# Seeding the output-store semaphores from the Vector engine, with shifted waits and an extra store wait before the odd batch is normalised

A Trainium2 kernel in raw Bass, reviewed for correctness before it was run.

## The reference

~~~python
import numpy as np
import jax
import jax.numpy as jnp
def _softmax(x, axis=-1):
    return jax.nn.softmax(x, axis=axis)
def _gelu(x):
    return jax.nn.gelu(x, approximate=True)
def _silu(x):
    return jax.nn.silu(x)
def _sigmoid(x):
    return jax.nn.sigmoid(x)
def _layernorm(x, axis=-1, eps=1e-05):
    m = jnp.mean(x, axis=axis, keepdims=True)
    v = jnp.var(x, axis=axis, keepdims=True)
    return (x - m) / jnp.sqrt(v + eps)
def _scatter_add(tgt, idx, src, axis=0):
    return tgt.at[idx].add(src)
def _segment_sum(src, seg, n):
    return jax.ops.segment_sum(src, seg, n)
kernel_name = 'mk_prb_d1_jaxref_r4_c64dc7'
def setup_inputs(seed: int=0):
    np.random.seed(seed)
    _w = jnp.asarray
    def _L0_attn_setup():
        import jax, jax.numpy as jnp
        import numpy as np
        DIM = 256
        EPS = 1e-05
        def _layernorm(x, w, b):
            mu = jnp.mean(x, axis=-1, keepdims=True)
            var = jnp.mean(jnp.square(x - mu), axis=-1, keepdims=True)
            return (x - mu) * jax.lax.rsqrt(var + EPS) * w + b
        key = jax.random.key(seed)
        ks = jax.random.split(key, 7)
        C = DIM
        x = jax.random.normal(ks[0], (4, 1024, C), dtype=jnp.float32)
        norm_w = jnp.ones((C,), dtype=jnp.float32)
        norm_b = jnp.zeros((C,), dtype=jnp.float32)
        s = 1.0 / np.sqrt(C)
        qkv_w = jax.random.uniform(ks[1], (3 * C, C), dtype=jnp.float32, minval=-s, maxval=s)
        qkv_b = jax.random.uniform(ks[2], (3 * C,), dtype=jnp.float32, minval=-s, maxval=s)
        proj_w = jax.random.uniform(ks[3], (C, C), dtype=jnp.float32, minval=-s, maxval=s)
        proj_b = jax.random.uniform(ks[4], (C,), dtype=jnp.float32, minval=-s, maxval=s)
        return {'x': x, 'norm_w': norm_w, 'norm_b': norm_b, 'qkv_w': qkv_w, 'qkv_b': qkv_b, 'proj_w': proj_w, 'proj_b': proj_b}
    _L0_attn_in = _L0_attn_setup()
    def _L0_ffn_setup():
        import jax, jax.numpy as jnp
        import numpy as np
        B, S, D, H, E = (8, 512, 256, 1024, 16)
        key = jax.random.key(seed)
        ks = jax.random.split(key, 4)
        sd = 1.0 / np.sqrt(D).astype(np.float32)
        sh = 1.0 / np.sqrt(H).astype(np.float32)
        return {'x': jax.random.normal(ks[0], (B, S, D), jnp.float32), 'Wg': jax.random.normal(ks[1], (D, E), jnp.float32) * sd, 'bg': jnp.zeros((E,), jnp.float32), 'W1': jax.random.normal(ks[2], (E, D, H), jnp.float32) * sd, 'b1': jnp.zeros((E, H), jnp.float32), 'W2': jax.random.normal(ks[3], (E, H, D), jnp.float32) * sh, 'b2': jnp.zeros((E, D), jnp.float32)}
    _L0_ffn_in = _L0_ffn_setup()
    _d = {'L0_attn_x': _L0_attn_in['x'], 'L0_attn_norm_w': _L0_attn_in['norm_w'], 'L0_attn_norm_b': _L0_attn_in['norm_b'], 'L0_attn_qkv_w': _L0_attn_in['qkv_w'], 'L0_attn_qkv_b': _L0_attn_in['qkv_b'], 'L0_attn_proj_w': _L0_attn_in['proj_w'], 'L0_attn_proj_b': _L0_attn_in['proj_b'], 'L0_ffn_Wg': _L0_ffn_in['Wg'], 'L0_ffn_bg': _L0_ffn_in['bg'], 'L0_ffn_W1': _L0_ffn_in['W1'], 'L0_ffn_b1': _L0_ffn_in['b1'], 'L0_ffn_W2': _L0_ffn_in['W2'], 'L0_ffn_b2': _L0_ffn_in['b2']}
    _x0 = _d['L0_attn_x']
    _d['L0_attn_x'] = jax.random.normal(jax.random.fold_in(jax.random.key(seed), 1), (4, 2048, 256), dtype=_x0.dtype)
    del _x0
    return _d
def reference(L0_attn_x, L0_attn_norm_w, L0_attn_norm_b, L0_attn_qkv_w, L0_attn_qkv_b, L0_attn_proj_w, L0_attn_proj_b, L0_ffn_Wg, L0_ffn_bg, L0_ffn_W1, L0_ffn_b1, L0_ffn_W2, L0_ffn_b2):
    def _L0_attn_ref(x, norm_w, norm_b, qkv_w, qkv_b, proj_w, proj_b):
        import jax, jax.numpy as jnp
        import numpy as np
        DIM = 256
        EPS = 1e-05
        def _layernorm(x, w, b):
            mu = jnp.mean(x, axis=-1, keepdims=True)
            var = jnp.mean(jnp.square(x - mu), axis=-1, keepdims=True)
            return (x - mu) * jax.lax.rsqrt(var + EPS) * w + b
        B, T, C = x.shape
        residual = x
        h = _layernorm(x, norm_w, norm_b)
        qkv = jnp.einsum('btc,oc->bto', h, qkv_w) + qkv_b
        q, k, v = (qkv[..., :C], qkv[..., C:2 * C], qkv[..., 2 * C:])
        attn = jnp.einsum('btc,bsc->bts', q, k) / jnp.sqrt(jnp.float32(C))
        o = jnp.einsum('bts,bsc->btc', attn, v)
        o = jnp.einsum('btc,oc->bto', o, proj_w) + proj_b
        return residual + o
    def _L0_ffn_ref(x, Wg, bg, W1, b1, W2, b2):
        import jax, jax.numpy as jnp
        import numpy as np
        B, S, D, H, E = (8, 512, 256, 1024, 16)
        d = x.shape[-1]
        xf = x.reshape(-1, d)
        n_tok = xf.shape[0]
        n_exp = Wg.shape[1]
        cap = -(-n_tok // n_exp)
        score = jax.nn.softmax(xf @ Wg + bg, axis=-1)
        gate = jnp.max(score, axis=-1)
        idx = jnp.argmax(score, axis=-1)
        onehot = jax.nn.one_hot(idx, n_exp, dtype=jnp.int32)
        pos = jnp.sum((jnp.cumsum(onehot, axis=0) - 1) * onehot, axis=-1)
        keep = pos < cap
        safe_pos = jnp.where(keep, pos, cap - 1)
        buf = jnp.zeros((n_exp, cap, d), x.dtype).at[idx, safe_pos].add(jnp.where(keep[:, None], xf, 0.0))
        h = jax.nn.relu(jnp.einsum('ecd,edh->ech', buf, W1) + b1[:, None, :])
        y = jnp.einsum('ech,ehd->ecd', h, W2) + b2[:, None, :]
        out = y[idx, safe_pos] * gate[:, None]
        out = jnp.where(keep[:, None], out, 0.0)
        return out.reshape(x.shape)
    x = L0_attn_x
    xn = _layernorm(x, axis=-1)
    x = x + _L0_attn_ref(xn, L0_attn_norm_w, L0_attn_norm_b, L0_attn_qkv_w, L0_attn_qkv_b, L0_attn_proj_w, L0_attn_proj_b) + _L0_ffn_ref(xn, L0_ffn_Wg, L0_ffn_bg, L0_ffn_W1, L0_ffn_b1, L0_ffn_W2, L0_ffn_b2)
    return x
_drawn_inputs = setup_inputs
def setup_inputs(seed=0):
    import zlib
    import numpy as np
    out = dict(_drawn_inputs(seed))
    spreads = {'L0_attn_norm_w': (1.0, 0.2),
     'L0_attn_norm_b': (0.0, 0.1),
     'L0_ffn_bg': (0.0, 0.8),
     'L0_ffn_b1': (0.0, 0.8),
     'L0_ffn_b2': (0.0, 2.0)}
    factors = {'L0_attn_proj_b': 50.537, 'L0_ffn_Wg': 6.164, 'L0_ffn_W1': 7.359, 'L0_ffn_W2': 6.08}
    for name, (base, spread) in spreads.items():
        noise = np.random.default_rng([zlib.crc32(name.encode()), seed]).standard_normal(out[name].shape)
        drawn = base * np.exp(spread * noise) if base else spread * noise
        out[name] = jnp.asarray(drawn.astype(out[name].dtype))
    for name, factor in factors.items():
        out[name] = (out[name] * factor).astype(out[name].dtype)
    return out
~~~

## The kernel before

This version passed the check below.

Parts that the change does not touch are left out, as marked.

~~~python
from contextlib import ExitStack
import concourse.bass as bass
from concourse import mybir
from concourse.alu_op_type import AluOpType as ALU
ACT = mybir.ActivationFunctionType
F32 = mybir.dt.float32
F32R = mybir.dt.float32r
U32 = mybir.dt.uint32
AX = mybir.AxisListType.X
P = 128
NB = 4
T = 2048
C = 256
KC = C // P
J = T // P
PAIRS = J // 2
E = 16
H = 1024
HC = H // P
NTOK = NB * T
CAP = -(-NTOK // E)
S = CAP // P
EPS = 1e-5
ZW = C + 2
SKIP = 2.0 * NTOK
PIECES = 4
HALVES = (slice(0, J // 2), slice(J // 2, J))
WARM_UP = 20
META = 4
def program(nc, x, norm_w, norm_b, qkv_w, qkv_b, proj_w, proj_b, Wg, bg, W1, b1, W2, b2, out):
    table = nc.dram_tensor("slot_records", (E * CAP, META), F32).ap()
# ... lines 32 to 35 left out
    with ExitStack() as ctx:
        def sb(name, shape, dt=F32, stack=None):
            return (stack or ctx).enter_context(nc.sbuf_tensor(name, shape, dt))
        def sem(name):
            return ctx.enter_context(nc.semaphore(name))
        def two(name, shape, dt=F32, stack=None):
            return [sb(f"{name}{q}", shape, dt, stack) for q in range(2)]
        bank = [ctx.enter_context(nc.psum_tensor(f"bank{n}", [P, 512], F32)) for n in range(8)]
# ... lines 44 to 53 left out
        rev = sb("rev", [P, E])
        token1 = sb("token1", [P, NB * J])
        wqkv = sb("wqkv", [P, 6, ZW])
        wp = sb("wp", [P, KC, C])
# ... lines 58 to 63 left out
        AT = sb("AT", [P, KC, C + 1])
# ... lines 65 to 73 left out
        G = sb("G", [P, KC, C + 1])
        Tm = sb("Tm", [P, KC, C])
        Tlast = sb("Tlast", [P, C])
        M = two("M", [P, KC, C])
# ... lines 78 to 81 left out
        st = sb("st", [P, J, 6])
        s1 = sb("s1", [P, 8, J])
        stds = two("stds", [P, 2, J])
        var2 = two("var2", [P, 2, J])
# ... lines 86 to 90 left out
        L = sb("L", [P, J, E])
        D = sb("D", [P, J, E])
# ... lines 93 to 169 left out
        o_summed = sem("o_summed")
        o_stored = [sem(f"o_stored{q}") for q in range(2)]
        rec_loaded = sem("rec_loaded")
        ids_ready = sem("ids_ready")
# ... lines 174 to 195 left out
        def _(sp):
# ... lines 197 to 221 left out
            load_bias(1, 1)
            for b in range(NB):
                for h in range(2):
                    sp.wait_ge(o_summed, PAIRS * b + PAIRS // 2 * (h + 1) + 1)
                    sp.dma_start(ob[b, :, HALVES[h], :], osb[b % 2][:, HALVES[h], :]).then_inc(o_stored[b % 2], 16)
                    if b + 2 < NB:
                        sp.wait_ge(meta_scattered[b % 2], 16 * J * (b // 2 + 1))
                        load_x(b + 2, h)
# ... lines 230 to 240 left out
        def _(pool):
# ... lines 242 to 245 left out
            nc.gpsimd.memset(z[1][:, :, C:ZW], 1.0).then_inc(consts_made, 1)
            nc.gpsimd.iota(rev[:], pattern=[[-1, E]], base=E, channel_multiplier=0,
                           allow_small_or_imprecise_dtypes=True).then_inc(consts_made, 1)
            nc.gpsimd.iota(token1[:], pattern=[[T, NB], [1, J]], base=1, channel_multiplier=J,
                           allow_small_or_imprecise_dtypes=True).then_inc(consts_made, 1)
            pool.wait_ge(consts_made, 7)
            nc.gpsimd.affine_select(out=ident[:], in_=ones[:], compare_op=ALU.is_equal, fill=0.0, base=0,
                                    pattern=[[-1, P]], channel_multiplier=1).then_inc(consts_made, 1)
            nc.gpsimd.affine_select(out=tri[:], in_=ones[:], compare_op=ALU.is_gt, fill=0.0, base=0,
                                    pattern=[[1, P]], channel_multiplier=-1).then_inc(consts_made, 1)
            nc.gpsimd.memset(scan_mask[:, :, 0:1], 0.0).then_inc(consts_made, 1)
            pool.wait_ge(table_zeroed, 16)
            for b in range(NB):
                pool.wait_ge(meta_ready, b + 1)
                for j in range(J):
                    nc.gpsimd.indirect_dma_start(
                        out=table, out_offset=bass.IndirectOffsetOnAxis(ap=dst[b % 2][:, j:j + 1], axis=0),
                        in_=meta[b % 2][:, j, :], in_offset=None, bounds_check=E * CAP - 1,
                        oob_is_err=False).then_inc(meta_scattered[b % 2], 16)
            for q in range(2):
                nc.gpsimd.memset(xg[q][:], 0.0).then_inc(idx_copied, 1)
            pool.wait_ge(rec_loaded, 16)
            slots = rec[:].rearrange("p (n m) -> p n m", m=META)
            nc.gpsimd.tensor_scalar(idf[:, 0, :], slots[:, :, 0], 0.0, SKIP, ALU.is_equal, ALU.mult).then_inc(ids_ready, 1)
            nc.gpsimd.tensor_scalar(idf[:, 1, :], slots[:, :, 0], 1.0, None, ALU.subtract).then_inc(ids_ready, 1)
            pool.wait_ge(ids_ready, 2)
            nc.gpsimd.tensor_tensor(idf[:, 2, :], idf[:, 0, :], idf[:, 1, :], ALU.add).then_inc(ids_ready, 1)
            pool.wait_ge(ids_ready, 3)
            nc.gpsimd.tensor_copy(ids[:], idf[:, 2, :]).then_inc(ids_ready, 1)
            pool.wait_ge(ids_ready, 4)
            copied = [2]
            passed = [0]
            def wait_for(semaphore, value, gates=0):
                pool.wait_ge(gate_passed, gates + passed[0])
                pool.wait_ge(semaphore, value)
                nc.gpsimd.tensor_tensor(gate[:], ones[:, 0:2], ones[:, 0:2], ALU.add).then_inc(gate_passed, 1)
                passed[0] += 1
            def take_index(to, e, base, gates):
                copied[0] += 1
                nc.gpsimd.tensor_copy(to[:], ids[:, bass.ds(e * S, S)]).then_inc(idx_copied, 1)
                wait_for(idx_copied, base + copied[0], gates)
            def gather_x(e, q, base=0, gates=0):
                take_index(idx_x[q], e, base, gates)
                for s in range(S):
                    nc.gpsimd.indirect_dma_start(
                        out=xg[q][:, s, :], out_offset=None, in_=xrows,
                        in_offset=bass.IndirectOffsetOnAxis(ap=idx_x[q][:, s:s + 1], axis=0),
                        bounds_check=NTOK - 1, oob_is_err=False).then_inc(xg_loaded[q], 16)
            def gather_res(e, q, base=0, gates=0):
                take_index(idx_o[q], e, base, gates)
                for s in range(S):
                    nc.gpsimd.indirect_dma_start(
                        out=res[q][:, s, :], out_offset=None, in_=orows,
                        in_offset=bass.IndirectOffsetOnAxis(ap=idx_o[q][:, s:s + 1], axis=0),
                        bounds_check=NTOK - 1, oob_is_err=False).then_inc(res_loaded[q], 16)
            def scatter(q):
                for s in range(S):
                    nc.gpsimd.indirect_dma_start(
                        out=orows, out_offset=bass.IndirectOffsetOnAxis(ap=idx_o[q][:, s:s + 1], axis=0),
                        in_=res[q][:, s, :], in_offset=None, bounds_check=NTOK - 1,
                        oob_is_err=False).then_inc(res_stored[q], 16)
            gather_x(0, 0)
            gather_x(1, 1)
            pool.wait_ge(o_summed, NB * PAIRS + 1)
            for q in range(2):
                pool.wait_ge(o_stored[q], NB // 2 * 32)
            for q in range(2):
                nc.gpsimd.memset(res[q][:], 0.0).then_inc(idx_copied, 1)
            copied[0] += 2
            for q in range(2):
                gather_res(q, q)
            with pool.Fori(0, E // 2 - 1) as i:
                base, gates = 4 * i, 10 * i
                for q in range(2):
                    e = 2 * i + q
                    wait_for(xn_ready, e + 1, gates)
                    gather_x(e + 2, q, base, gates)
                    wait_for(res_ready, e + 1, gates)
                    scatter(q)
                    wait_for(res_stored[q], S * 16 * (i + 1), gates)
                    gather_res(e + 2, q, base, gates)
            for q in range(2):
                pool.wait_ge(res_ready, E - 1 + q)
                scatter(q)
        @block.tensor
        def _(pe):
            mm = nc.tensor.matmul
            pe.wait_ge(consts_made, 10)
            for _ in range(WARM_UP):
                mm(bank[7][:, 0:P], tri[:], ones[:], start=True, stop=True)
            pe.wait_ge(proj_w_loaded, 16)
            for oc in range(KC):
                for c in range(KC):
                    nc.tensor.transpose(bank[0][:, (oc * KC + c) * P:(oc * KC + c + 1) * P],
                                        wp[:, c, oc * P:(oc + 1) * P], ident[:])
            pe.wait_ge(b1_loaded, 16)
            nc.tensor.transpose(bank[1][:, 0:P], b1rows[:], ident[:]).then_inc(setup_pe, 1)
            pe.wait_ge(setup_dve, 1)
            for kc in range(KC):
                for oc in range(KC):
                    mm(bank[2 + kc][:, 0:C + 1], wqkv[:, KC + oc, kc * P:(kc + 1) * P], wqkv[:, oc, 0:C + 1],
                       start=(oc == 0), stop=(oc == KC - 1))
            for mc in range(KC):
                for oc in range(KC):
                    mm(bank[4][:, mc:mc + 1], wqkv[:, oc, mc * P:(mc + 1) * P], wqkv[:, KC + oc, C:C + 1],
                       start=(oc == 0), stop=(oc == KC - 1))
            for oc in range(KC):
                mm(bank[4][:, KC:KC + 1], wqkv[:, oc, C:C + 1].to_broadcast([P, P]), wqkv[:, KC + oc, C:C + 1],
                   start=(oc == 0), stop=(oc == KC - 1))
            pe.wait_ge(setup_act, 3)
            for kc in range(KC):
                for oc in range(KC):
                    mm(bank[5][:, kc * C:(kc + 1) * C], wqkv[:, 2 * KC + oc, kc * P:(kc + 1) * P], wpT[:, oc, :],
                       start=(oc == 0), stop=(oc == KC - 1))
            for oc in range(KC):
                last = mm(bank[6][:, 0:C], wqkv[:, 2 * KC + oc, C:C + 1].to_broadcast([P, P]), wpT[:, oc, :],
                          start=(oc == 0), stop=(oc == KC - 1))
            last.then_inc(setup_pe, 1)
            pe.wait_ge(setup_act, 10)
            pe.wait_ge(router_w_loaded, 48)
            def transposes(q, k):
                for u in range(2):
                    for c in range(KC):
                        last = nc.tensor.transpose(tr_ps[k % 2][:, (c * 2 + u) * P:(c * 2 + u + 1) * P],
                                                   z[q][:, 2 * k + u, c * P:(c + 1) * P], ident[:])
                last.then_inc(tr_done, 1)
            def gram(q, k):
                for u in range(2):
                    j = 2 * k + u
                    for c in range(KC):
                        last = mm(g_ps[c][:, c * P:C + 1], z[q][:, j, c * P:(c + 1) * P], z[q][:, j, c * P:C + 1],
# ... lines 377 to 414 left out
            def out_pair(b, q, k):
# ... lines 416 to 423 left out
                last.then_inc(o_done, 1)
            with pe.Fori(0, NB // 2) as i:
                for q in range(2):
                    b = 2 * i + q
# ... lines 428 to 475 left out
            def expert(i, q, last_one=False):
# ... lines 477 to 491 left out
                for s in range(S):
# ... lines 493 to 502 left out
                    if s % 2 == 1:
                        last.then_inc(y_done, 1)
            pe.wait_ge(o_summed, NB * PAIRS + 1)
            xn_transposes(0, 0)
            with pe.Fori(0, E // 2 - 1) as i:
# ... lines 508 to 512 left out
        def _(act):
            act.wait_ge(consts_made, 10)
            nc.scalar.activation(root1[:], ones[:, 0:1], ACT.Sqrt)
            nc.scalar.activation(ones_r[:], ones[0:2, :], ACT.Copy).then_inc(setup_act, 1)
            act.wait_ge(setup_pe, 1)
            nc.scalar.activation(wpT[:].rearrange("p a c -> p (a c)"), bank[0][:], ACT.Copy).then_inc(setup_act, 1)
            nc.scalar.activation(b1T[:], bank[1][:, 0:P], ACT.Copy).then_inc(setup_act, 1)
            def roots(q, n, js):
                act.wait_ge(var_ready, n)
                nc.scalar.activation(stds[q][:, :, js], var2[q][:, :, js], ACT.Sqrt).then_inc(std_ready, 1)
            roots(0, 1, HALVES[0])
            act.wait_ge(setup_pe, 2)
            scale = float(C) ** -0.5
            for kc in range(KC):
                nc.scalar.activation(AT[:, kc, :], bank[2 + kc][:, 0:C + 1], ACT.Copy, scale=scale).then_inc(setup_act, 1)
            nc.scalar.activation(Acol[:], bank[4][:, 0:KC], ACT.Copy, scale=scale).then_inc(setup_act, 1)
            nc.scalar.activation(Alast[:], bank[4][:, KC:KC + 1], ACT.Copy, scale=scale).then_inc(setup_act, 1)
            nc.scalar.activation(Bsum[:], bank[6][:, 0:C], ACT.Copy, scale=float(T)).then_inc(setup_act, 1)
            nc.scalar.activation(Blast[:], bank[6][:, 0:C], ACT.Copy).then_inc(setup_act, 1)
            nc.scalar.activation(Bm[:].rearrange("p k c -> p (k c)"), bank[5][:], ACT.Copy).then_inc(setup_act, 1)
            def add_xn(q, k):
                for u in range(2):
                    j = 2 * k + u
                    last = nc.scalar.activation(xs[q][:, j, :], xs[q][:, j, :], ACT.Identity,
                                                bias=nmr[q][:, j:j + 1], scale=rp1[q][:, j:j + 1])
                last.then_inc(xr_ready, 1)
            def save_zT(q, b, k):
                act.wait_ge(tr_done, PAIRS * b + k + 1)
                nc.scalar.activation(zT[q][:, :, 2 * k * P:(2 * k + 2) * P],
                                     tr_ps[k % 2][:].rearrange("p (c t) -> p c t", c=KC), ACT.Copy).then_inc(zT_ready, 1)
            def exps(b):
                act.wait_ge(shifted_ready, b + 1)
                nc.scalar.activation(Ex[:], D[:], ACT.Exp).then_inc(exp_ready, 1)
            with act.Fori(0, NB // 2) as i:
                nc.scalar.activation(root1[:], ones[:, 0:1], ACT.Sqrt)
                for k in range(PAIRS):
                    if k == 2:
                        roots(0, 3 * i + 2, HALVES[1])
                    if k == 5:
                        roots(1, 3 * i + 3, slice(0, J))
                    save_zT(0, 2 * i, k)
                for k in range(PAIRS):
                    save_zT(1, 2 * i + 1, k)
                    if k == 0:
                        act.wait_ge(factors_ready, 3 * i + 2)
                        act.wait_ge(z_ready[0], PAIRS * i + PAIRS)
                    add_xn(0, k)
                    if k == 2:
                        exps(2 * i)
                exps(2 * i + 1)
                act.wait_ge(factors_ready, 3 * i + 3)
                act.wait_ge(z_ready[1], PAIRS * i + PAIRS)
                for k in range(PAIRS):
                    add_xn(1, k)
                with act.If(i < NB // 2 - 1):
                    roots(0, 3 * i + 4, HALVES[0])
            for q in range(2):
                act.wait_ge(meta_scattered[q], NB // 2 * J * 16)
            act.dma_start(rec[:].rearrange("p (e m) -> p e m", e=E),
                          table.rearrange("(e p s) m -> p e (s m)", e=E, s=S)).then_inc(rec_loaded, 16)
            def round_weights(e, q, pieces):
                for n in pieces:
                    raw, hi, _ = weight_piece(q, n)
                    if n % 2 == 0:
                        act.wait_ge(w1_loaded if n == 0 else w2_loaded, 16 * e + 16)
                    nc.scalar.activation(hi, raw, ACT.Copy).then_inc(w_hi_ready, 1)
            def round_xnT(e):
                for c in range(KC):
                    act.wait_ge(xt_done, 2 * e + c + 1)
                    nc.scalar.activation(xnT_hi[:, c, :], xt_ps[c][:], ACT.Copy).then_inc(xnT_hi_ready, 1)
            def hidden(e):
                for n in range(HC):
                    act.wait_ge(h_done, HC * e + n + 1)
                    act.wait_ge(h_lo_ready, HC * e + n + 1)
                    bias = b1T[:, bass.ds(e * HC + n, 1)]
                    nc.scalar.activation(relu[n % 2][:], h_ps[n % 4][:], ACT.Relu, bias=bias)
                    nc.scalar.activation(hT_hi[:, n, :], h_ps[n % 4][:], ACT.Relu, bias=bias).then_inc(h_hi_ready, 1)
            round_weights(0, 0, range(PIECES))
            round_xnT(0)
            for q in range(2):
                act.wait_ge(o_stored[q], NB // 2 * 32)
            with act.Fori(0, E // 2 - 1) as i:
                for q in range(2):
                    hidden(2 * i + q)
                    round_xnT(2 * i + q + 1)
                    round_weights(2 * i + q + 1, 1 - q, range(PIECES))
            hidden(E - 2)
            round_xnT(E - 1)
            round_weights(E - 1, 1, range(PIECES))
            hidden(E - 1)
        @block.vector
        def _(dve):
            v = nc.vector
            at = [0]
            start = [0]
            chain = [dve_chain]
            def link(op):
                op.then_inc(chain[0], 1)
                at[0] += 1
                dve.wait_ge(chain[0], start[0] + at[0])
            dve.wait_ge(fold_w_loaded, 64)
            for o in range(6):
                link(v.tensor_tensor_reduce(L[:].rearrange("p j e -> p (j e)"), wqkv[:, o, 0:C], nb_[:], 1.0, 0.0,
                                            ALU.mult, ALU.add, dots[:, o:o + 1]))
            v.tensor_tensor(wqkv[:, :, 0:C], wqkv[:, :, 0:C], nw[:].rearrange("p (a c) -> p a c", a=1).to_broadcast([P, 6, C]),
                            ALU.mult)
            link(v.memset(wqkv[:, :, C:ZW], 0.0))
            v.memset(total[0][:], 0.0)
            v.tensor_tensor(wqkv[:, :, C], dots[:], qkvb[:], ALU.add).then_inc(setup_dve, 1)
            v.memset(s1[:, 6, :], 0.0).then_inc(g_saved, 1)
            v.memset(s1[:, 7, :], 0.0).then_inc(o_summed, 1)
            dve.wait_ge(consts_made, 10)
            dve.wait_ge(router_w_loaded, 48)
            def stats(i, q, h):
                dve.wait_ge(x_loaded[q][h], 16 * i + 16)
                for j in range(h * J // 2, (h + 1) * J // 2):
                    last = v.bn_stats(st[:, j, :], xs[q][:, j, :])
                link(last)
            def variances(q, js):
                me, mo, ve, vo = st[:, js, 1], st[:, js, 4], st[:, js, 2], st[:, js, 5]
                v.tensor_tensor(s1[:, 0, js], me, mo, ALU.add)
                v.tensor_tensor(s1[:, 1, js], me, mo, ALU.subtract)
                link(v.tensor_tensor(s1[:, 2, js], ve, vo, ALU.add))
                v.tensor_scalar(mean[q][:, js], s1[:, 0, js], 0.5, None, ALU.mult)
                v.tensor_tensor(s1[:, 3, js], s1[:, 1, js], s1[:, 1, js], ALU.mult)
                link(v.tensor_scalar(s1[:, 4, js], s1[:, 2, js], 1.0 / C, None, ALU.mult))
                link(v.scalar_tensor_tensor(s1[:, 5, js], s1[:, 3, js], 0.25, s1[:, 4, js], ALU.mult, ALU.add))
                link(v.tensor_scalar(var2[q][:, 0, js], s1[:, 5, js], EPS, None, ALU.add))
                v.scalar_tensor_tensor(var2[q][:, 1, js], var2[q][:, 0, js], EPS, s1[:, 5, js],
                                       ALU.mult, ALU.add).then_inc(var_ready, 1)
            def scales(q, n, js):
                dve.wait_ge(std_ready, n)
                link(v.reciprocal(rstd[q][:, :, js], stds[q][:, :, js]))
            def normalise(q, js):
                for j in range(js.start, js.stop):
                    last = v.tensor_scalar(z[q][:, j, 0:C], xs[q][:, j, :], mean[q][:, j:j + 1],
                                           rstd[q][:, 1, j:j + 1], ALU.subtract, ALU.mult)
                    if j % 2 == 1:
                        last.then_inc(z_ready[q], 1)
            def factors(q, js):
                v.tensor_tensor(s2[q][:, js], stds[q][:, 1, js], rstd[q][:, 0, js], ALU.mult)
                v.tensor_scalar(rp1[q][:, js], rstd[q][:, 0, js], 1.0, None, ALU.add)
                v.scalar_tensor_tensor(nmr[q][:, js], mean[q][:, js], -1.0, rstd[q][:, 0, js],
                                       ALU.mult, ALU.mult).then_inc(factors_ready, 1)
            def over_e(ap):
                return ap.rearrange("p (j a) -> p j a", a=1).to_broadcast([P, J, E])
            def over_j(ap):
                return ap.rearrange("p (a e) -> p a e", a=1).to_broadcast([P, J, E])
            def route_1(b, q, n):
                dve.wait_ge(logits_done, b + 1)
                dve.wait_ge(factors_ready, n)
                link(v.tensor_tensor(key[:], lg_ps[q][:, 0:J * E].rearrange("p (j e) -> p j e", e=E), over_e(s2[q][:]), ALU.mult))
                link(v.tensor_tensor(L[:], key[:], over_j(bgb[:]), ALU.add))
                link(v.tensor_reduce(r1[:, 0, :], L[:], AX, ALU.max))
                v.tensor_tensor(D[:], L[:], over_e(r1[:, 0, :]), ALU.subtract).then_inc(shifted_ready, 1)
                dve.wait_ge(shifted_ready, b + 1)
                link(v.scalar_tensor_tensor(key[:], D[:], 0.0, over_j(rev[:]), ALU.is_ge, ALU.mult))
                link(v.tensor_reduce(r1[:, 1, :], key[:], AX, ALU.max))
                link(v.tensor_tensor(onehot[:].rearrange("p e j -> p j e"), over_j(rev[:]), over_e(r1[:, 1, :]), ALU.is_equal))
                v.tensor_tensor_scan(count[:].rearrange("p e j -> p (e j)"), scan_mask[:].rearrange("p e j -> p (e j)"),
                                     onehot[:].rearrange("p e j -> p (e j)"), 0.0, ALU.mult, ALU.add).then_inc(count_ready, 1)
                dve.wait_ge(count_ready, b + 1)
                v.tensor_scalar(r1[:, 2, :], r1[:, 1, :], -float(CAP), float(E * CAP - 1), ALU.mult, ALU.add)
                link(v.tensor_tensor(total[1 - q][:], total[q][:], count[:, :, J - 1], ALU.add))
            def route_2(b, q):
                dve.wait_ge(prefix_done, b + 1)
                link(v.tensor_tensor(posm[:], count[:], lg_ps[q][:, J * E:J * E + E].rearrange("p (e a) -> p e a", a=1).to_broadcast([P, E, J]), ALU.add))
                link(v.tensor_tensor(key[:].rearrange("p j e -> p e j"), posm[:], onehot[:], ALU.mult))
                link(v.tensor_reduce(r1[:, 3, :], key[:], AX, ALU.add))
                v.tensor_tensor(r1[:, 4, :], r1[:, 3, :], r1[:, 2, :], ALU.add)
                link(v.tensor_scalar(r1[:, 5, :], r1[:, 3, :], float(CAP), SKIP, ALU.is_gt, ALU.mult))
                v.tensor_tensor(dst[q][:], r1[:, 4, :], r1[:, 5, :], ALU.add)
                v.tensor_copy(meta[q][:, :, 0], token1[:, bass.ds(b * J, J)])
                v.tensor_copy(meta[q][:, :, 1], mean[q][:])
                v.tensor_copy(meta[q][:, :, 2], rstd[q][:, 0, :])
                dve.wait_ge(exp_ready, b + 1)
                link(v.tensor_reduce(r1[:, 6, :], Ex[:], AX, ALU.add))
                v.reciprocal(meta[q][:, :, 3], r1[:, 6, :]).then_inc(meta_ready, 1)
            def save_gram(b):
                dve.wait_ge(g_done, b + 1)
                v.tensor_copy(G[:, 0, :], g_ps[0][:, 0:C + 1])
                v.tensor_copy(G[:, 1, P:C + 1], g_ps[1][:, P:C + 1]).then_inc(g_saved, 1)
            def save_mirror(pb, b):
                dve.wait_ge(chain_done, 3 * b + 1)
                v.tensor_copy(G[:, 1, 0:P], pb[:, C:C + P]).then_inc(chain_saved, 1)
            def save_t(pa, pb, b):
                dve.wait_ge(chain_done, 3 * b + 2)
                v.scalar_tensor_tensor(Tlast[:], pb[:, 0:C], 1.0, Bsum[:], ALU.mult, ALU.add)
                for c in range(KC):
                    last = v.scalar_tensor_tensor(Tm[:, c, :], Blast[:], G[:, c, C:C + 1], pa[:, c * C:(c + 1) * C],
                                                  ALU.mult, ALU.add)
                last.then_inc(chain_saved, 1)
                dve.wait_ge(chain_saved, 3 * b + 2)
            def save_m(pa, pb, b, q):
                dve.wait_ge(chain_done, 3 * b + 3)
                for c in range(KC):
                    last = v.scalar_tensor_tensor(M[q][:, c, :], Tlast[:], Acol[:, c:c + 1], pa[:, c * C:(c + 1) * C],
                                                  ALU.mult, ALU.add)
                last.then_inc(chain_saved, 1)
                link(v.scalar_tensor_tensor(c1[:], Tlast[0:2, :], Alast[0:2, 0:1], pb[0:2, 0:C], ALU.mult, ALU.add))
                link(v.tensor_tensor(c1[:], c1[:], bp[0:2, :], ALU.add))
                link(v.tensor_copy(c_hi[:], c1[:]))
                link(v.tensor_tensor(c_parts[q][:], c1[:], c_hi[:].bitcast(F32), ALU.subtract))
                v.tensor_copy(c_parts[q][0:1, :], c_hi[0:1, :].bitcast(F32)).then_inc(c_ready, 1)
            def sum_pair(b, q, k):
                dve.wait_ge(xr_ready, PAIRS * b + k + 1)
                dve.wait_ge(o_done, PAIRS * b + k + 1)
                v.tensor_tensor(osb[q][:, 2 * k:2 * k + 2, :], xs[q][:, 2 * k:2 * k + 2, :],
                                out_bank(k)[:].rearrange("p (j c) -> p j c", c=C), ALU.add).then_inc(o_summed, 1)
            stats(0, 0, 0)
            variances(0, HALVES[0])
            scales(0, 1, HALVES[0])
            normalise(0, HALVES[0])
            stats(0, 0, 1)
            variances(0, HALVES[1])
            factors(0, HALVES[0])
            BODY, AHEAD = 40, 11
            before = at[0]
            at[0] = 0
            with dve.Fori(0, NB // 2) as i:
                start[0] = i * BODY + before
                scales(0, 3 * i + 2, HALVES[1])
                normalise(0, HALVES[1])
                factors(0, HALVES[1])
                stats(i, 1, 0)
                stats(i, 1, 1)
                variances(1, slice(0, J))
                scales(1, 3 * i + 3, slice(0, J))
                normalise(1, slice(0, J))
                factors(1, slice(0, J))
                save_gram(2 * i)
                save_mirror(o_ps[1], 2 * i)
                route_1(2 * i, 0, 3 * i + 2)
                save_t(o_ps[0], o_ps[1], 2 * i)
                route_2(2 * i, 0)
                save_m(o_ps[0], o_ps[1], 2 * i, 0)
                save_gram(2 * i + 1)
                route_1(2 * i + 1, 1, 3 * i + 3)
                save_mirror(tr_ps[1], 2 * i + 1)
                sum_pair(2 * i, 0, 0)
                route_2(2 * i + 1, 1)
                sum_pair(2 * i, 0, 1)
                save_t(tr_ps[0], tr_ps[1], 2 * i + 1)
                for k in range(2, 5):
                    sum_pair(2 * i, 0, k)
                save_m(tr_ps[0], tr_ps[1], 2 * i + 1, 1)
                for k in range(5, PAIRS):
                    sum_pair(2 * i, 0, k)
                for k in range(PAIRS):
                    sum_pair(2 * i + 1, 1, k)
                    if k in (3, PAIRS - 1):
                        h = k // (PAIRS - 1)
                        order, chain[0] = (chain[0], start[0], at[0]), ahead_chain
                        start[0], at[0] = i * AHEAD + h * 6, 0
                        with dve.If(i < NB // 2 - 1):
                            stats(i + 1, 0, h)
                            variances(0, HALVES[h])
                            if h == 0:
                                dve.wait_ge(o_stored[0], 32 * i + 32)
                                scales(0, 3 * i + 4, HALVES[0])
                                normalise(0, HALVES[0])
                                factors(0, HALVES[0])
                        assert at[0] == (6, 5)[h], at[0]
                        chain[0], start[0], at[0] = order
            assert at[0] == BODY, at[0]
            start[0] = before + (NB // 2) * BODY
            at[0] = 0
            v.memset(s1[:, 6, :], 0.0).then_inc(y_free, 2)
            v.memset(s1[:, 7, :], 0.0).then_inc(h_lo_ready, 2)
            def record(e, s, m):
                return rec[:, bass.ds((e * S + s) * META + m, 1)]
            def normalise_rows(i, q, e):
                dve.wait_ge(xg_loaded[q], 16 * S * (i + 1))
                for s in range(S):
                    last = v.tensor_scalar(xn[q][:, s, :], xg[q][:, s, :], record(e, s, 1), record(e, s, 2),
                                           ALU.subtract, ALU.mult)
                last.then_inc(xn_ready, 1)
            def low(lo, value, hi):
                return v.tensor_tensor(lo, value, hi.bitcast(F32), ALU.subtract)
            def low_weights(e, q, pieces):
                for n in pieces:
                    raw, hi, lo = weight_piece(q, n)
                    dve.wait_ge(w_hi_ready, PIECES * e + n + 1)
                    low(lo, raw, hi).then_inc(w_lo_ready, 1)
            def low_xnT(e):
                for c in range(KC):
                    dve.wait_ge(xnT_hi_ready, 2 * e + c + 1)
                    low(xnT_lo[:, c, :], xt_ps[c][:], xnT_hi[:, c, :]).then_inc(xnT_lo_ready, 1)
            def low_hidden(e, n):
                dve.wait_ge(h_hi_ready, HC * e + n + 1)
                low(hT_lo[:, n, :], relu[n % 2][:], hT_hi[:, n, :]).then_inc(h_lo_ready, 1)
            def expert(i, q, last_one=False):
                e = 2 * i + q
                for n in range(HC):
                    low_hidden(e, n)
                    if n == 3 and not last_one:
                        normalise_rows(i + q, 1 - q, e + 1)
                if not last_one:
                    low_xnT(e + 1)
                dve.wait_ge(res_loaded[q], 16 * S * (i + 1))
                dve.wait_ge(b2_loaded[q], 16 * (i + 1))
                for s in range(S):
                    last = v.scalar_tensor_tensor(res[q][:, s, :], b2b[q][:], record(e, s, 3), res[q][:, s, :],
                                                  ALU.mult, ALU.add)
                link(last)
                if not last_one:
                    low_weights(e + 1, 1 - q, range(PIECES))
                for s in range(S):
                    if s % 2 == 0:
                        dve.wait_ge(y_done, 2 * e + s // 2 + 1)
                    last = v.scalar_tensor_tensor(res[q][:, s, :], y_ps[s // 2][:, s % 2 * C:(s % 2 + 1) * C],
                                                  record(e, s, 3), res[q][:, s, :], ALU.mult, ALU.add)
                    if s == 1:
                        last.then_inc(y_free, 1)
                last.then_inc(y_free, 1)
                dve.wait_ge(y_free, 2 * e + 4)
                v.memset(s1[:, 6, :], 0.0).then_inc(res_ready, 1)
            normalise_rows(0, 0, 0)
            low_weights(0, 0, range(0, PIECES // 2))
            low_xnT(0)
            low_weights(0, 0, range(PIECES // 2, PIECES))
            for q in range(2):
                dve.wait_ge(o_stored[q], NB // 2 * 32)
            base = start[0] + at[0]
            at[0] = 0
            with dve.Fori(0, E // 2 - 1) as i:
                start[0] = base + 2 * i
                expert(i, 0)
                expert(i, 1)
            assert at[0] == 2
            start[0] = base + 2 * (E // 2 - 1)
            at[0] = 0
            expert(E // 2 - 1, 0)
            expert(E // 2 - 1, 1, last_one=True)
_INS = ["L0_attn_x", "L0_attn_norm_w", "L0_attn_norm_b", "L0_attn_qkv_w", "L0_attn_qkv_b", "L0_attn_proj_w",
        "L0_attn_proj_b", "L0_ffn_Wg", "L0_ffn_bg", "L0_ffn_W1", "L0_ffn_b1", "L0_ffn_W2", "L0_ffn_b2"]
def kernel(**inputs):
    import numpy as np
    import concourse.bacc as bacc
    from concourse.bass_utils import run_bass_kernel_spmd
    nc = bacc.Bacc("TRN2", target_bir_lowering=False, num_devices=1)
    arrays, args = {}, []
    for name in _INS:
        a = np.ascontiguousarray(inputs[name])
        arrays[f"in_{name}"] = a
        args.append(nc.dram_tensor(f"in_{name}", a.shape, mybir.dt.from_np(a.dtype), kind="ExternalInput").ap())
    out = nc.dram_tensor("out", (NB, T, C), F32, kind="ExternalOutput").ap()
    program(nc, *args, out)
    r = run_bass_kernel_spmd(nc, [arrays], core_ids=[0])
    return r.results[0]["out"]
~~~

## The change

The change makes the reuse of the odd batch's buffers wait explicitly for that batch's output stores, as the even batch's path already does. Each `o_stored[q]` receives one seed increment from a small Vector memset, so the new loop wait, `32 * i + 1`, is a positive value on the first trip and covers both earlier stores on the second. Every other shown wait on `o_stored` is raised by one to match. The arithmetic is otherwise unchanged.

~~~diff
--- before.py
+++ after.py
@@ -307,9 +307,9 @@
             gather_x(0, 0)
             gather_x(1, 1)
             pool.wait_ge(o_summed, NB * PAIRS + 1)
             for q in range(2):
-                pool.wait_ge(o_stored[q], NB // 2 * 32)
+                pool.wait_ge(o_stored[q], NB // 2 * 32 + 1)
             for q in range(2):
                 nc.gpsimd.memset(res[q][:], 0.0).then_inc(idx_copied, 1)
             copied[0] += 2
             for q in range(2):
@@ -589,9 +589,9 @@
                     nc.scalar.activation(hT_hi[:, n, :], h_ps[n % 4][:], ACT.Relu, bias=bias).then_inc(h_hi_ready, 1)
             round_weights(0, 0, range(PIECES))
             round_xnT(0)
             for q in range(2):
-                act.wait_ge(o_stored[q], NB // 2 * 32)
+                act.wait_ge(o_stored[q], NB // 2 * 32 + 1)
             with act.Fori(0, E // 2 - 1) as i:
                 for q in range(2):
                     hidden(2 * i + q)
                     round_xnT(2 * i + q + 1)
@@ -620,8 +620,10 @@
             v.memset(total[0][:], 0.0)
             v.tensor_tensor(wqkv[:, :, C], dots[:], qkvb[:], ALU.add).then_inc(setup_dve, 1)
             v.memset(s1[:, 6, :], 0.0).then_inc(g_saved, 1)
             v.memset(s1[:, 7, :], 0.0).then_inc(o_summed, 1)
+            for q in range(2):
+                v.memset(s1[:, 6 + q, :], 0.0).then_inc(o_stored[q], 1)
             dve.wait_ge(consts_made, 10)
             dve.wait_ge(router_w_loaded, 48)
             def stats(i, q, h):
                 dve.wait_ge(x_loaded[q][h], 16 * i + 16)
@@ -737,8 +739,9 @@
                 stats(i, 1, 0)
                 stats(i, 1, 1)
                 variances(1, slice(0, J))
                 scales(1, 3 * i + 3, slice(0, J))
+                dve.wait_ge(o_stored[1], 32 * i + 1)
                 normalise(1, slice(0, J))
                 factors(1, slice(0, J))
                 save_gram(2 * i)
                 save_mirror(o_ps[1], 2 * i)
@@ -767,9 +770,9 @@
                         with dve.If(i < NB // 2 - 1):
                             stats(i + 1, 0, h)
                             variances(0, HALVES[h])
                             if h == 0:
-                                dve.wait_ge(o_stored[0], 32 * i + 32)
+                                dve.wait_ge(o_stored[0], 32 * i + 33)
                                 scales(0, 3 * i + 4, HALVES[0])
                                 normalise(0, HALVES[0])
                                 factors(0, HALVES[0])
                         assert at[0] == (6, 5)[h], at[0]
@@ -831,9 +834,9 @@
             low_weights(0, 0, range(0, PIECES // 2))
             low_xnT(0)
             low_weights(0, 0, range(PIECES // 2, PIECES))
             for q in range(2):
-                dve.wait_ge(o_stored[q], NB // 2 * 32)
+                dve.wait_ge(o_stored[q], NB // 2 * 32 + 1)
             base = start[0] + at[0]
             at[0] = 0
             with dve.Fori(0, E // 2 - 1) as i:
                 start[0] = base + 2 * i
~~~

## The check

The check is the build for the chip, then a run in the instruction-level simulator with its race detector on. The run must end, and the outputs must be finite and agree with the reference within bounds. The ways it can end:

A. it passes
B. a data race: two accesses to the same memory (SBUF, PSUM or DRAM) that nothing orders, a PSUM bank conflict among them
C. a semaphore race: a wait that different increments can meet, or an increment or clear that is not ordered with a wait and can change what the wait sees
D. deadlock or hang: instructions wait on each other for ever, whether the build finds the cycle, the simulator stops, or the run times out
E. NaN or inf turns up in an output or on the way
F. wrong values: finite, but they differ from the reference by more than the check allows
G. a read of memory that was never written or still holds another tile's data, or an access out of bounds
H. the build refuses the kernel: no space, an operand or instruction that the hardware rules do not allow, or a check of the builder such as low-precision accumulation
I. the chip stops the program with an error

## The review, before the run

**Seed memsets (least trusted).** The new loop issues `v.memset(s1[:, 6 + q, :], 0.0).then_inc(o_stored[q], 1)` for q = 0 and 1. The two lines just above already write the same rows: `v.memset(s1[:, 6, :], 0.0).then_inc(g_saved, 1)` and `v.memset(s1[:, 7, :], 0.0).then_inc(o_summed, 1)`.

The Vector stream is therefore row 6, row 7, row 6, row 7, with no wait between. Each row gets two writes, and nothing waits for the first write's completion. Every memset stores zero, so values cannot go wrong, but the check runs with a race detector.

The old code consistently orders two writes of the same bytes on the Vector engine or on Pool:
- `link(v.memset(wqkv[:, :, C:ZW], 0.0))` is waited on before column C is written again. `dots` was already linked by then.
- `link(v.tensor_tensor(c_parts[q][:], ...))` precedes the overwrite of row 0. Its inputs were already linked.
- The six `tensor_tensor_reduce` calls that share scratch `L` are each linked, although `dots` uses separate columns.
- The Pool `gate` tile waits on `gate_passed` before each rewrite.
- The old adjacent seeds use rows 6 and 7 separately, both in setup and before the experts.

Later memsets of row 6 sit behind many chain waits. The new pair has none. The Trainium skill's VectorE page likewise says that the pipeline drain is not a data-visibility fence. It measures read-after-write only, so write-after-write rests on the code's own habit.

**`o_stored` counts.** Each q has one seed plus two batches of two 16-increment stores, so the final value is 1 + 64 = 65. This matches `NB // 2 * 32 + 1` on Pool, Activation and Vector.
- `32 * i + 33` runs only at i = 0. It needs 33, the seed plus both stores of batch 0. Batch 2's stores follow later `sum_pair` calls, so they cannot fill it.
- `32 * i + 1` needs 1 at i = 0, met by the seed alone. It needs 33 at i = 1, met by the seed plus both stores of batch 1. Batch 3's stores are issued after sums that follow this wait.
- No partial DMA count can replace a missing store at any of these values.

**Mixed increments.** The DMA page of the Trainium skill advises a dedicated DMA semaphore that is zero at first DMA use, with waits at multiples of 16. This breaks that advice. The seed is still ordered before every store, through Vector order, `o_summed` and SP's wait. A builder or simulator objection is a smaller risk. An old-valued wait in the omitted SP lines is another, but none is visible.

**Deadlock.** At i = 1 the new wait needs batch 1's stores. SP issues them after sums from trip 0. `stats(i, 1, 1)` already waits for a load that SP issues after the second store. There is no cycle. The even path is unchanged apart from the offset.

**Buffer reuse.** The added wait only strengthens ordering for the `osb[1]` store and for later Vector writes, including `sum_pair(2 * i + 1, 1, k)`. The first use is unaffected.

**Chain counts.** Neither the memsets nor the wait goes through `link`, so `BODY` = 40, `AHEAD` = 11 and the 6/5 split hold.

**Shapes and initialisation.** `s1` is `[P, 8, J]`, so rows 6 and 7 are in bounds. `variances` uses rows 0 to 5 only. The memsets read nothing.

**PSUM and numerics.** No bank, matmul flag or arithmetic changed.

If the detector accepts in-order same-engine overwrites, the version should pass. The explicit ordering elsewhere argues that it does not.

A 0.18, B 0.65, C 0.07, D 0.02, E 0.01, F 0.01, G 0.01, H 0.04, I 0.01.

Forecast: B.

## The result

The version failed with a data race.

~~~text
RaceCondition: Single-core race (core 0)
WRITE(s1) without proper synchronization with prior op WRITE(s1) which is DVE instruction #17, but this WRITE is only synchronized with DVE instructions through #14.
Prior Instruction I-2410 : DVE Memset out=[dt.float32@s1_set+96:[[128, 128], [1, 16]]] mode=Const constant=0  update:S[g_saved]++1
Current Instruction I-2412 : DVE Memset out=[dt.float32@s1_set+96:[[128, 128], [1, 16]]] mode=Const constant=0  update:S[o_stored0]++1
~~~

## The repair

A later version passed the same check. Against the failing version:

~~~diff
--- before.py
+++ after.py
@@ -616,19 +616,19 @@
                                             ALU.mult, ALU.add, dots[:, o:o + 1]))
             v.tensor_tensor(wqkv[:, :, 0:C], wqkv[:, :, 0:C], nw[:].rearrange("p (a c) -> p a c", a=1).to_broadcast([P, 6, C]),
                             ALU.mult)
             link(v.memset(wqkv[:, :, C:ZW], 0.0))
             v.memset(total[0][:], 0.0)
             v.tensor_tensor(wqkv[:, :, C], dots[:], qkvb[:], ALU.add).then_inc(setup_dve, 1)
             v.memset(s1[:, 6, :], 0.0).then_inc(g_saved, 1)
             v.memset(s1[:, 7, :], 0.0).then_inc(o_summed, 1)
             for q in range(2):
-                v.memset(s1[:, 6 + q, :], 0.0).then_inc(o_stored[q], 1)
+                v.memset(r1[:, 6 + q, :], 0.0).then_inc(o_stored[q], 1)
             dve.wait_ge(consts_made, 10)
             dve.wait_ge(router_w_loaded, 48)
             def stats(i, q, h):
                 dve.wait_ge(x_loaded[q][h], 16 * i + 16)
                 for j in range(h * J // 2, (h + 1) * J // 2):
                     last = v.bn_stats(st[:, j, :], xs[q][:, j, :])
                 link(last)
             def variances(q, js):
                 me, mo, ve, vo = st[:, js, 1], st[:, js, 4], st[:, js, 2], st[:, js, 5]
~~~

## Why

**The fault.** The change adds a loop after two existing seeds:

`v.memset(s1[:, 6, :], 0.0).then_inc(g_saved, 1)`
`v.memset(s1[:, 7, :], 0.0).then_inc(o_summed, 1)`
`v.memset(s1[:, 6 + q, :], 0.0).then_inc(o_stored[q], 1)`

For q = 0 the loop writes row 6 again, and for q = 1 it writes row 7 again. The Vector engine issues rows 6, 7, 6, 7 with no wait between them. The next wait in the stream, `dve.wait_ge(consts_made, 10)`, stands after all four.

**Reading the message.** The output `s1_set+96:[[128, 128], [1, 16]]` is row 6: 6 × J = 6 × 16 = 96, with 16 elements per partition and a row step of 8 × 16 = 128. The prior instruction updates `g_saved` and the current one updates `o_stored0`. They are therefore the first seed and the q = 0 pass of the new loop.

The prior write is `DVE instruction #17`. Counting back from it in the code gives the tensor_tensor that writes column C (#16), the memset of `total[0]` (#15), and `link(v.memset(wqkv[:, :, C:ZW], 0.0))` (#14).

That `link` is the last Vector operation whose completion the engine waited for. The detector's "only synchronized with DVE instructions through #14" agrees with it. #17 is later, so the second write of row 6 has no recorded order behind the first. Issue order on one engine did not count as synchronisation.

The semaphores `g_saved` and `o_stored[0]` cannot supply the order, because the Vector engine waits on neither between the two writes. Row 7 has the same pattern, with `o_summed` as the earlier increment. The printed message names only row 6; that row 7 would also be reported is inferred.

**The repair.** One line changes: the seed target becomes `r1[:, 6 + q, :]`. The two new memsets no longer touch any byte of `s1`, so neither overlaps the earlier seeds. They are also disjoint from each other.

Row 6 of `r1` is written again in `route_2` by `link(v.tensor_reduce(r1[:, 6, :], Ex[:], AX, ALU.add))`, behind many chain waits. No shown code uses row 7 of `r1` otherwise. The allocation of `r1` is left out above, but the later version passed, so the index is accepted.

This cures the race rather than hiding it. The conflicting access is gone, so no order is needed. An alternative is to keep `s1` and put a Vector wait on the first seeds' completion before the loop (not run).

**What has nothing to do with it.** The raised waits, `NB // 2 * 32 + 1` on three engines and `32 * i + 33`, are untouched by the repair and passed with it. So is the new `dve.wait_ge(o_stored[1], 32 * i + 1)`. The mix of a compute seed of 1 and DMA increments of 16 on one semaphore drew no objection either.

**What is not settled.** The evidence does not show how the tool numbers instructions before #14. The check did not need the added wait, since the version without it had passed; whether a chip needs it was not tested.

## On a chip

Probably only the checker objects: both writes store 0.0 to the same bytes, no shown line reads rows 6 and 7 of `s1`, and the increments go to different semaphores, so either order of landing gives the same result. This rests on the code. The Trainium skill's "VectorE: DVE Perf Modes" measures stale same-engine read-after-write without a semaphore, but reports no measurement of two instructions writing the same bytes.

## The review in hindsight

The review was right, and the deciding step was to write out the stream as "row 6, row 7, row 6, row 7, with no wait between". It then asked what orders each pair, instead of stopping at the fact that both writes store zero.

It supported the call with the kernel's own habits: a `link` between overlapping writes, and a `gate_passed` wait before each rewrite of `gate`. It also noted that the older adjacent seeds used separate rows.

It separated what the skill page measures (read-after-write) from what it had to infer (write-after-write). The semaphore arithmetic it closed, 65 at the end and 33 and 1 inside the loop, stands: the repaired version kept those values and passed. No real flaw is visible.

## What to carry to other kernels

When a dummy write is added only to carry a semaphore increment, check its target as strictly as that of a real write. Find the previous accesses of those bytes, writes on the same engine included, and the wait that covers their completion. Storing the same constant does not exempt it, because the detector compares accesses and ordering, not values. Giving such writes scratch bytes that nothing unsynchronised has touched was enough here.
